# A change to a kernel

A Trainium2 kernel in raw Bass. Each change is traced through the code before it is run; then its result is given, and at the end why.

## The inputs

From the reference program:

~~~python
kernel_name = 'mk_dlrm_tower_d1_rec_r8_e66ad3'
~~~

The reference program's inputs, by name, type and shape:

~~~text
r_dense_features: float32 [2048, 128]
ids: int32 [2048, 26]
tbl_0: float32 [12500, 128]
tbl_1: float32 [1250, 128]
tbl_2: float32 [1250, 128]
tbl_3: float32 [1250, 128]
tbl_4: float32 [1000, 128]
tbl_5: float32 [1000, 128]
tbl_6: float32 [1250, 128]
tbl_7: float32 [12500, 128]
tbl_8: float32 [12500, 128]
tbl_9: float32 [125000, 128]
tbl_10: float32 [12500, 128]
tbl_11: float32 [1000, 128]
tbl_12: float32 [1250, 128]
tbl_13: float32 [1000, 128]
tbl_14: float32 [12500, 128]
tbl_15: float32 [12500, 128]
tbl_16: float32 [1000, 128]
tbl_17: float32 [1250, 128]
tbl_18: float32 [1000, 128]
tbl_19: float32 [12500, 128]
tbl_20: float32 [1000, 128]
tbl_21: float32 [1250, 128]
tbl_22: float32 [1000, 128]
tbl_23: float32 [1000, 128]
tbl_24: float32 [12500, 128]
tbl_25: float32 [1250, 128]
W_top1: float32 [607, 512]
b_top1: float32 [512]
W_top2: float32 [512, 256]
b_top2: float32 [256]
W_top3: float32 [256, 1]
~~~

## The kernel

This version passes the check below.

~~~python
from contextlib import ExitStack
import concourse.bass as bass
from concourse import mybir
F32 = mybir.dt.float32
I32 = mybir.dt.int32
U32 = mybir.dt.uint32
F32R = mybir.dt.float32r
ALU = mybir.AluOpType
ACT = mybir.ActivationFunctionType
B, D, F = 2048, 128, 26
C = F + 1
T = 128
PAIR = 2 * T
NP = B // PAIR
N1, N2 = 512, 256
QUAD = 4
GS = T // 4
COLS = 2
EACH = 4 // COLS
WIDE = 128 // COLS
BLK = EACH * C
BLKC = EACH * F
GB = 8
NG = GS // GB
NH = NG // 2
RISE = WIDE * (COLS - 1) + BLK
HALF = C // 2
RPC = 9
KP = RPC * HALF
NCH = C * HALF // KP
M1, M2 = N1 // 128, N2 // 128
SEL = 9
VS = 1000
VC = -(-VS // 128)
VP = VS // VC
SPRAY = VP // 16 * 16
STAGES = 2 * BLKC * GS // (VC * D)
RING = 3
EARLY = 2
FIRST = 3
PARTS = (0, 2, 5, SEL)
NGATHER = F - SEL
QUADS = [range(k, min(k + QUAD, NGATHER)) for k in range(0, NGATHER, QUAD)]
NQ = len(QUADS)
HIGH = -(1 << 12)
def feature_order(sizes):
    last = [n for n in range(F) if sizes[n] == VS][-SEL:]
    return [n for n in range(F) if n not in last] + last
def pair_rows():
    rows = [C * p + k for p in range(C - 1) for k in range(HALF)]
    return rows + list(range(HALF, 2 * HALF))
def selections(q, first, second):
    if first:
        starts = [0] + [FIRST + p * (SEL - FIRST) // (NQ - 1) for p in range(NQ)]
        return range(starts[q], starts[q + 1])
    n, early = NQ, EARLY if second else 1
    if not second:
        q, n = q - 1, n - 1
        if q < 0:
            return range(0)
    return range(early + q * (SEL - early) // n, early + (q + 1) * (SEL - early) // n)
def program(nc, x_t, ids, ids_t, tables, w_dense, w_pairs, b1, w2, b2, w3, out):
    ctx = ExitStack()
    with ctx:
        def sb(name, shape, dt=F32):
            return ctx.enter_context(nc.sbuf_tensor(name, shape, dt))
        def ps(name):
            return ctx.enter_context(nc.psum_tensor(name, [128, 512], F32))
        def sem(name):
            return ctx.enter_context(nc.semaphore(name))
        square = nc.dram_tensor("square", (C * F, PAIR), F32, kind="Internal").ap()
        ident = sb("ident", [128, 128])
        index = sb("index", [T, 2 * NP * F], I32)
        rows = [sb(f"rows{a}", [T, NGATHER, D]) for a in range(2)]
        feats = [sb(f"feats{a}", [D, GS, 4, C]) for a in range(2)]
        both_prods = sb("prods", [128, 2 * BLKC * GS])
        prods = [both_prods[:, a * BLKC * GS:(a + 1) * BLKC * GS].rearrange("p (c g) -> p c g", c=BLKC)
                 for a in range(2)]
        piece = [both_prods[:, k * VC * D:(k + 1) * VC * D].rearrange("p (c d) -> p c d", c=VC)
                 for k in range(STAGES)]
        pairs = sb("pairs", [KP, NCH, PAIR])
        ids_all = [sb(f"ids_all{b}", [128, SEL, PAIR], I32) for b in range(2)]
        row_of = sb("row_of", [128, VC], I32)
        onehot = [sb(f"onehot{k}", [128, VC, PAIR], F32R) for k in range(RING)]
        high = [sb(f"high{k}", [128, VC, D], F32R) for k in range(SEL)]
        low = [sb(f"low{k}", [128, VC, D], F32R) for k in range(SEL)]
        dense = sb("dense", [D, B])
        h1 = sb("h1", [128, M1, PAIR])
        h2 = sb("h2", [128, M2, PAIR])
        wdense = sb("wdense", [D, N1])
        wagain = h1.rearrange("p m s -> p (m s)")[:, 0:N1]
        wpairs = sb("wpairs", [KP, NCH, N1])
        w2s = sb("w2s", [128, M1, N2])
        w3s = sb("w3s", [128, M2])
        b1s = sb("b1s", [128, M1])
        b2s = sb("b2s", [128, M2])
        y = sb("y", [T, B // T])
        p_turn = [ps(f"p_turn{k}") for k in range(2)]
        p_pair = ctx.enter_context(nc.psum_tensor("p_gram", [128, 2, 512], F32))
        p_gram = [p_pair[:, k, :] for k in range(2)]
        masked = p_pair.rearrange("p b (c d) -> p (b c) d", d=D)
        p_sel = [ps(f"p_sel{k}") for k in range(2)]
        p_mlp = ps("p_mlp")
        p_rows = ps("p_rows")
        def bank1(m, tail):
            return (p_turn + p_sel)[m] if tail else p_mlp
        def bank2(m, tail):
            return p_gram[m] if tail else p_mlp
        s_zero = sem("s_zero")
        s_ident = sem("s_ident")
        s_row_of = sem("s_row_of")
        s_rows_kept = sem("s_rows_kept")
        s_dense = sem("s_dense")
        s_weights = sem("s_weights")
        s_wdense = sem("s_wdense")
        s_table = [sem(f"s_table{k}") for k in range(SEL)]
        s_masked = sem("s_masked")
        s_high = sem("s_high")
        s_low = sem("s_low")
        s_index = sem("s_index")
        s_rows = [[sem(f"s_rows{a}_{q}") for q in range(NQ)] for a in range(2)]
        s_turned = sem("s_turned")
        s_feats = sem("s_feats")
        s_fdense = sem("s_fdense")
        s_ids_all = [sem(f"s_ids_all{b}") for b in range(2)]
        s_first_ids = [sem(f"s_first_ids{n}") for n in range(len(PARTS) - 2)] + [s_ids_all[0]]
        s_onehot = sem("s_onehot")
        s_sel = sem("s_sel")
        s_fsel = sem("s_fsel")
        s_gram = sem("s_gram")
        s_prods = sem("s_prods")
        s_stored = [sem(f"s_stored{a}") for a in range(2)]
        s_pairs = sem("s_pairs")
        s_last = [sem(f"s_last{c}") for c in range(NCH)]
        s_h1 = sem("s_h1")
        s_h1r = sem("s_h1r")
        s_h2 = sem("s_h2")
        s_h2r = sem("s_h2r")
        s_y = sem("s_y")
        s_yr = sem("s_yr")
        s_out = sem("s_out")
        s_passed = sem("s_passed")
        def store_quarter(queue, a, js):
            for j in js:
                dst = square.rearrange("(f g) s -> f g s", g=F)
                lo = a * T + j * GS
                at, part = WIDE * (j // EACH) + C * (j % EACH), F * (j % EACH)
                queue.dma_start(dst[:, :, lo:lo + GS], prods[a][at:at + C, part:part + F, :]).then_inc(s_stored[a], 16)
        def load_chunks(queue, tiles, chunks):
            at, n = tiles[0] * T, len(tiles) * T
            for c in chunks:
                done = s_last[min(c, NCH - 1)] if tiles == (1,) else s_pairs
                k = min(RPC, C - 1 - c * RPC)
                if c < NCH:
                    src = bass.AP(square.tensor, C * RPC * c * PAIR + at,
                                  [[C * PAIR, k], [PAIR, HALF], [1, n]])
                    queue.dma_start(pairs[0:k * HALF, c, at:at + n], src).then_inc(done, 16)
                else:
                    src = bass.AP(square.tensor, HALF * PAIR + at, [[PAIR, HALF], [1, n]])
                    queue.dma_start(pairs[KP - HALF:KP, NCH - 1, at:at + n], src).then_inc(done, 16)
        block = ctx.enter_context(nc.Block())
        @block.sync
        def _(sp):
            def load_ids_all(i, b):
                src = ids_t[bass.ds(i, 1), :].to_broadcast([128, SEL * PAIR])
                sp.dma_start(ids_all[b].rearrange("p k s -> p (k s)"), src).then_inc(s_ids_all[b], 16)
            def load_first_ids(n):
                ks = slice(PARTS[n], PARTS[n + 1])
                src = ids_t[0:1, ks.start * PAIR:ks.stop * PAIR].to_broadcast([128, (ks.stop - ks.start) * PAIR])
                sp.dma_start(ids_all[0][:, ks, :].rearrange("p k s -> p (k s)"), src)\
                  .then_inc(s_first_ids[n], 16)
            def load_weights():
                sp.dma_start(wdense[:, :], w_dense[0, :, :]).then_inc(s_weights, 16)
                sp.dma_start(wagain, w_dense[1, :, :]).then_inc(s_weights, 16)
                sp.dma_start(wpairs[:, :, :], w_pairs.rearrange("c p n -> p c n")).then_inc(s_weights, 16)
                sp.dma_start(w2s[:, :, :], w2.rearrange("(k p) n -> p k n", p=128)).then_inc(s_weights, 16)
                sp.dma_start(w3s[:, :], w3).then_inc(s_weights, 16)
                sp.dma_start(b1s[:, :], b1).then_inc(s_weights, 16)
                sp.dma_start(b2s[:, :], b2).then_inc(s_weights, 16)
            sp.dma_start(index[:, :], ids).then_inc(s_index, 16)
            load_first_ids(0)
            for k in range(SEL):
                t = tables[F - 1 - k].rearrange("(p c) d -> p c d", c=VC)
                raw = piece[k % STAGES]
                if k >= STAGES:
                    sp.wait_ge(s_low, k - STAGES + 1)
                for p in (slice(0, SPRAY), slice(SPRAY, VP)):
                    sp.dma_start(raw[p, :, :], t[p, :, :]).then_inc(s_table[k], 16)
                if k < 2:
                    load_first_ids(k + 1)
                if k == 4:
                    load_ids_all(1, 1)
                if k == 1:
                    sp.dma_start(dense[:, 0:PAIR], x_t[:, 0:PAIR]).then_inc(s_dense, 16)
            def store(i, a, first=False, js=range(4)):
                sp.wait_ge(s_prods, (2 * i + a + 1) * NG)
                sp.sem_inc(s_passed, 1)
                if a == 0 and not first:
                    sp.wait_ge(s_pairs, 64 * i)
                store_quarter(sp, a, js)
            def read_back(i, tiles, first=False, chunks=range(NCH + 1)):
                for a in tiles:
                    sp.wait_ge(s_stored[a], 64 * i + 64)
                    sp.sem_inc(s_passed, 1)
                if not first:
                    sp.wait_ge(s_h1, M1 * i)
                load_chunks(sp, tiles, chunks)
            def pair(i, b, first=False, second=False, last=False, late=False):
                if not first:
                    store(i - 1, 1, first=second)
                    read_back(i - 1, (0, 1), first=second)
                if first:
                    sp.dma_start(dense[:, PAIR:B], x_t[:, PAIR:B]).then_inc(s_dense, 16)
                store(i, 0, first=first)
                if not (last or late):
                    sp.wait_ge(s_onehot, SEL * (i + 1))
                    sp.sem_inc(s_passed, 1)
                    load_ids_all(i + 2, b)
                if first:
                    load_weights()
                if last:
                    read_back(i, (0,))
            pair(0, 0, first=True)
            pair(1, 1, second=True)
            with sp.Fori(1, NP // 2 - 1) as h:
                for b in range(2):
                    pair(2 * h + b, b)
            pair(NP - 2, 0, late=True)
            pair(NP - 1, 1, last=True)
            store(NP - 1, 1, js=(0, 1))
            read_back(NP - 1, (1,), chunks=(0, 1))
            sp.wait_ge(s_yr, NP + 1)
            sp.dma_start(out, y[:, :]).then_inc(s_out, 16)
            sp.wait_ge(s_out, 16)
        @block.gpsimd
        def _(pool):
            def pair(i, first=False):
                for a in range(2):
                    for q, quad in enumerate(QUADS):
                        if not first:
                            pool.wait_ge(s_turned, NQ * (2 * i - 2 + a) + q + 1)
                            pool.sem_inc(s_passed, 1)
                        for f in quad:
                            pool.indirect_dma_start(
                                out=rows[a][:, f, :], out_offset=None, in_=tables[f],
                                in_offset=bass.IndirectOffsetOnAxis(
                                    ap=index[:, (2 * i + a) * F + f:(2 * i + a) * F + f + 1].bitcast(U32), axis=0),
                            ).then_inc(s_rows[a][q], 16)
            pool.iota(row_of[:, :], pattern=[[1, VC]], base=0, channel_multiplier=VC).then_inc(s_row_of, 1)
            pool.wait_ge(s_zero, 1)
            pool.affine_select(out=ident[:, :], in_=ident[:, :], compare_op=ALU.not_equal, fill=1.0,
                               base=0, pattern=[[-1, 128]], channel_multiplier=1).then_inc(s_ident, 1)
            pool.wait_ge(s_index, 16)
            pair(0, first=True)
            for i in range(1, NP):
                pair(i)
        @block.tensor
        def _(pe):
            def turn(i, a, q, first=False):
                n = NQ * (2 * i + a) + q
                quad = QUADS[q]
                pe.wait_ge(s_rows[a][q], 16 * len(quad) * (i + 1))
                if not (first and a == 0 and q < 2):
                    pe.wait_ge(s_feats, n - 1)
                for k, f in enumerate(quad):
                    mm = pe.transpose(p_turn[(NQ * a + q) % 2][:, k * T:k * T + T], rows[a][:, f, :],
                                      ident[:, :])
                mm.then_inc(s_turned, 1)
            def select(i, k, first=False, second=False):
                n = SEL * i + k
                pe.wait_ge(s_onehot, n + 1)
                if first or second:
                    pe.wait_ge(s_high, k + 1)
                    pe.wait_ge(s_low, k + 1)
                if not (first and k < 2):
                    pe.wait_ge(s_fsel, n - 1 if SEL % 2 == 0 or k > 0 else n)
                for c in range(VC):
                    hot = onehot[k % RING][0:VP, c, :]
                    for part in (high, low):
                        mm = pe.matmul(p_sel[k % 2][:, 0:PAIR], part[k][0:VP, c, :], hot,
                                       start=(c == 0 and part is high),
                                       stop=(c == VC - 1 and part is low))
                mm.then_inc(s_sel, 1)
            def gram(i, a, banks):
                t = 2 * i + a
                if 0 in banks:
                    pe.wait_ge(s_feats, NQ * (t + 1))
                    pe.wait_ge(s_fsel, SEL * (i + 1))
                    pe.wait_ge(s_fdense, t + 1)
                for b in banks:
                    n = NG * t + b
                    if not (isinstance(n, int) and n < 2):
                        pe.wait_ge(s_prods, n - 1)
                    for k in range(GB):
                        for tile in range(COLS):
                            js = slice(EACH * tile, EACH * tile + EACH)
                            group = feats[a][:, GB * b + k, js, :].rearrange("d j f -> d (j f)")
                            mm = pe.matmul(p_gram[b % 2][WIDE * tile:WIDE * tile + BLK, BLKC * k:BLKC * k + BLKC], group,
                                           feats[a][:, GB * b + k, js, 1:C], start=True, stop=True)
                    mm.then_inc(s_gram, 1)
            def layer1(i, m, first=False):
                if m >= 1:
                    pe.wait_ge(s_h1r, M1 * i + m)
                elif not first:
                    pe.wait_ge(s_yr, i)
                cols = slice(128 * m, 128 * m + 128)
                pe.matmul(bank1(m, False)[:, 0:PAIR], wdense[:, cols], dense[:, bass.ds(i * PAIR, PAIR)],
                          start=True, stop=False)
                if m == 0:
                    pe.wait_ge(s_pairs, 64 * (i + 1))
                for c in range(NCH):
                    mm = pe.matmul(bank1(m, False)[:, 0:PAIR], wpairs[:, c, cols], pairs[:, c, :],
                                   start=False, stop=(c == NCH - 1))
                mm.then_inc(s_h1, 1)
            def layer1_dense(tile):
                for m in range(M1):
                    pe.matmul(bank1(m, True)[:, 0:T], wdense[:, 128 * m:128 * m + 128],
                              dense[:, tile * T:tile * T + T], start=True, stop=False)
            def layer1_pairs(own, last=False):
                for c in range(NCH):
                    if last:
                        pe.wait_ge(s_last[c], 32 if c == NCH - 1 else 16)
                    elif c == 0:
                        pe.wait_ge(s_pairs, 64 * NP)
                    for m in range(M1):
                        mm = pe.matmul(bank1(m, True)[:, 0:T], wpairs[:, c, 128 * m:128 * m + 128],
                                       pairs[:, c, own], start=False, stop=(c == NCH - 1))
                        if c == NCH - 1:
                            mm.then_inc(s_h1, 1)
            def layer2(u, own, blocks=range(M2), tail=False):
                if not tail:
                    pe.wait_ge(s_h1r, M1 * (u + 1))
                for m in blocks:
                    if not tail and m >= 1:
                        pe.wait_ge(s_h2r, M2 * u + m)
                    for k in range(M1):
                        if tail and m == 0:
                            pe.wait_ge(s_h1r, M1 * u + k + 1)
                        mm = pe.matmul(bank2(m, tail)[:, 0:own.stop - own.start],
                                       w2s[:, k, 128 * m:128 * m + 128], h1[:, k, own],
                                       start=(k == 0), stop=(k == M1 - 1))
                    mm.then_inc(s_h2, 1)
            def layer3(u, own):
                for a in range(own.start // T, own.stop // T):
                    for k in range(M2):
                        if a == own.start // T and (k == 0 or own.stop - own.start == T):
                            pe.wait_ge(s_h2r, M2 * u + (k + 1 if own.stop - own.start == T else M2))
                        mm = pe.matmul(p_mlp[:, a:a + 1], h2[:, k, a * T:a * T + T], w3s[:, k:k + 1],
                                       start=(k == 0), stop=(k == M2 - 1))
                mm.then_inc(s_y, 1)
            both = slice(0, PAIR)
            def pair(i, first=False, second=False, last=False):
                if second:
                    gram(0, 1, range(NG))
                for q in range(NQ):
                    if first:
                        for k in selections(q, first, second):
                            select(i, k, first, second)
                    turn(i, 0, q, first)
                    if q < 2 and not (first or second):
                        gram(i - 1, 1, range(NH * q, NH * q + (NH + 1) // 2))
                        if q == 0:
                            select(i, 0)
                        gram(i - 1, 1, range(NH * q + (NH + 1) // 2, NH * q + NH))
                    for k in selections(q, first, second) if not first else ():
                        select(i, k, first, second)
                if second:
                    pe.wait_ge(s_weights, 112)
                    pe.wait_ge(s_wdense, 1)
                    pe.wait_ge(s_dense, 32)
                for q in range(NQ):
                    turn(i, 1, q, first)
                    if q < 2:
                        for m in range(2 * q, 2 * q + 2):
                            if not first:
                                layer1(i - 1, m, first=second)
                            gram(i, 0, range(NH * m // 2, NH * (m + 1) // 2))
                    if first and q < EARLY:
                        select(1, q, second=True)
                    if q in (2, 3) and not first:
                        layer2(i - 1, both, (q - 2,))
                    if q == NQ - 1 and not (first or last):
                        layer3(i - 1, both)
            pe.wait_ge(s_ident, 1)
            pair(0, first=True)
            pair(1, second=True)
            with pe.Fori(2, NP - 1) as i:
                pair(i)
            pair(NP - 1, last=True)
            gram(NP - 1, 1, range(NG))
            layer1_dense(2 * (NP - 1))
            layer3(NP - 2, both)
            layer1_pairs(slice(0, T))
            pe.wait_ge(s_prods, 2 * NP * NG)
            layer2(NP - 1, slice(0, T), tail=True)
            layer1_dense(2 * NP - 1)
            pe.wait_ge(s_yr, NP - 1)
            layer3(NP - 1, slice(0, T))
            layer1_pairs(slice(T, PAIR), last=True)
            layer2(NP, slice(T, PAIR), tail=True)
            pe.wait_ge(s_yr, NP)
            layer3(NP, slice(T, PAIR))
        @block.scalar
        def _(act):
            def keep(i, a, q, first=False):
                quad = QUADS[q]
                act.wait_ge(s_turned, NQ * (2 * i + a) + q + 1)
                dst = feats[a][:, :, :, 1 + quad[0]:1 + quad[-1] + 1].rearrange("d g j f -> d f j g")
                src = p_turn[(NQ * a + q) % 2][:, 0:len(quad) * T].rearrange("d (f j g) -> d f j g", j=4, g=GS)
                nc.scalar.activation(dst, src, ACT.Copy).then_inc(s_feats, 1)
            def high_bits(k):
                act.wait_ge(s_masked, k + 1)
                nc.scalar.activation(high[k][0:VP, :, :], masked[0:VP, :, :], ACT.Copy).then_inc(s_high, 1)
            def keep_dense(i, a):
                src = dense[:, bass.ds((2 * i + a) * T, T)].rearrange("d (j g) -> d j g", j=4)
                nc.scalar.activation(feats[a][:, :, :, 0].rearrange("d g j -> d j g"), src,
                                     ACT.Copy).then_inc(s_fdense, 1)
            def keep_selected(i, k, first=False):
                f = C - 1 - k
                if k == 0 and not first:
                    act.wait_ge(s_gram, NG * 2 * i)
                act.wait_ge(s_sel, SEL * i + k + 1)
                for a in range(2):
                    src = p_sel[k % 2][:, a * T:a * T + T].rearrange("d (j g) -> d j g", j=4)
                    ins = nc.scalar.activation(feats[a][:, :, :, f].rearrange("d g j -> d j g"), src, ACT.Copy)
                ins.then_inc(s_fsel, 1)
            def keep_prods(i, a, banks, first=False):
                t = 2 * i + a
                if first:
                    act.wait_ge(s_low, SEL)
                if banks[0] == 0 and not first:
                    act.wait_ge(s_stored[a], 64 * i)
                for b in banks:
                    act.wait_ge(s_gram, NG * t + b + 1)
                    src = p_gram[b % 2][0:RISE, 0:GB * BLKC].rearrange("p (g c) -> p c g", g=GB)
                    nc.scalar.activation(prods[a][0:RISE, :, GB * b:GB * b + GB], src, ACT.Copy)\
                      .then_inc(s_prods, 1)
            def pair(i, first=False, second=False):
                if not first:
                    act.wait_ge(s_gram, NG * (2 * i - 1))
                keep_dense(i, 0)
                if second:
                    keep_prods(0, 1, range(NG), first=True)
                for q in range(NQ):
                    if first:
                        for k in selections(q, first, second):
                            if k + 2 < SEL:
                                high_bits(k + 2)
                            keep_selected(i, k, first)
                    keep(i, 0, q, first)
                    if not (first or second) and q < 2:
                        keep_prods(i - 1, 1, range(NH * q, NH * q + NH))
                    if second and q == 0:
                        for k in range(EARLY):
                            keep_selected(i, k)
                    if q == 1 and not (first or second):
                        keep_selected(i, 0)
                    for k in selections(q, first, second) if not first else ():
                        keep_selected(i, k, first)
                keep_dense(i, 1)
                for q in range(NQ):
                    keep(i, 1, q, first)
                    if q < 2:
                        keep_prods(i, 0, range(NH * q, NH * q + NH), first=first)
            for k in range(2):
                high_bits(k)
            act.wait_ge(s_dense, 16)
            pair(0, first=True)
            act.wait_ge(s_dense, 32)
            pair(1, second=True)
            with act.Fori(2, NP) as i:
                pair(i)
            keep_prods(NP - 1, 1, range(NG))
            act.wait_ge(s_prods, 2 * NP * NG)
            store_quarter(act, 1, (2, 3))
            act.wait_ge(s_stored[1], 64 * NP)
            load_chunks(act, (1,), (2, 3))
        @block.vector
        def _(dve):
            def split_high(k):
                dve.wait_ge(s_table[k], 32)
                if k > 0:
                    dve.wait_ge(s_low, k)
                raw = piece[k % STAGES]
                nc.vector.tensor_scalar(masked[0:VP, :, :].bitcast(I32), raw[0:VP, :, :].bitcast(I32),
                                        HIGH, None, ALU.bitwise_and).then_inc(s_masked, 1)
            def split_low(k):
                dve.wait_ge(s_masked, k + 1)
                dve.wait_ge(s_high, k + 1)
                raw = piece[k % STAGES]
                nc.vector.tensor_tensor(low[k][0:VP, :, :], raw[0:VP, :, :], masked[0:VP, :, :],
                                        ALU.subtract).then_inc(s_low, 1)
            def make_onehot(i, b, k, first=False):
                if first and k in PARTS:
                    dve.wait_ge(s_first_ids[PARTS.index(k)], 16)
                elif k == 0:
                    dve.wait_ge(s_ids_all[b], 16 * (i // 2 + 1) if isinstance(i, int) else 8 * (i - b) + 16)
                if k >= RING:
                    dve.wait_ge(s_sel, SEL * i + k - RING + 1)
                elif k == 0 and not first:
                    dve.wait_ge(s_sel, SEL * i)
                at = ids_all[b][:, k, :]
                at = bass.AP(at.tensor, at.offset, [list(at.ap[0]), [0, VC], [1, PAIR]])
                of = p_rows[:, 0:VC].bitcast(I32)
                of = bass.AP(of.tensor, of.offset, [list(of.ap[0]), [1, VC], [0, PAIR]])
                nc.vector.tensor_tensor(onehot[k % RING][:, :, :], at, of, ALU.is_equal).then_inc(s_onehot, 1)
            def relu1(u, own, m, tail=False):
                dve.wait_ge(s_h1, M1 * u + m + 1)
                nc.vector.tensor_scalar(h1[:, m, own], bank1(m, tail)[:, 0:own.stop - own.start],
                                        b1s[:, m:m + 1], 0.0, ALU.add, ALU.max).then_inc(s_h1r, 1)
            def relu2(u, own, m, tail=False):
                dve.wait_ge(s_h2, M2 * u + m + 1)
                nc.vector.tensor_scalar(h2[:, m, own], bank2(m, tail)[:, 0:own.stop - own.start],
                                        b2s[:, m:m + 1], 0.0, ALU.add, ALU.max).then_inc(s_h2r, 1)
            def result(u, tile, own):
                own = slice(own.start // T, own.stop // T)
                dve.wait_ge(s_y, u + 1)
                nc.vector.tensor_copy(y[:, bass.ds(tile, own.stop - own.start)], p_mlp[:, own])\
                         .then_inc(s_yr, 1)
            nc.vector.memset(ident[:, :], 0.0).then_inc(s_zero, 1)
            dve.wait_ge(s_row_of, 1)
            nc.vector.tensor_copy(p_rows[:, 0:VC].bitcast(I32), row_of[:, :]).then_inc(s_rows_kept, 1)
            dve.wait_ge(s_rows_kept, 1)
            make_onehot(0, 0, 0, first=True)
            for k in range(SEL):
                split_high(k)
                if k + 1 < SEL:
                    make_onehot(0, 0, k + 1, first=True)
                split_low(k)
            def pair(i, b, second=False, last=False):
                own = slice(0, PAIR)
                for k in range(RING, SEL):
                    make_onehot(i, b, k)
                if second:
                    dve.wait_ge(s_weights, 112)
                    nc.vector.tensor_tensor(wdense[:, :], wdense[:, :], wagain, ALU.add)\
                             .then_inc(s_wdense, 1)
                for m in range(M1):
                    relu1(i - 1, own, m)
                    if m % 2 == 1 and not last:
                        make_onehot(i + 1, 1 - b, m // 2)
                for m in range(M2):
                    relu2(i - 1, own, m)
                result(i - 1, 2 * (i - 1), own)
                if not last:
                    for k in range(M1 // 2, RING):
                        make_onehot(i + 1, 1 - b, k)
            for k in range(RING):
                make_onehot(1, 1, k)
            pair(1, 1, second=True)
            with dve.Fori(1, NP // 2 - 1) as h:
                for b in range(2):
                    pair(2 * h + b, b)
            pair(NP - 2, 0)
            pair(NP - 1, 1, last=True)
            for a in range(2):
                own = slice(a * T, a * T + T)
                for m in range(M1):
                    relu1(NP - 1 + a, own, m, tail=True)
                for m in range(M2):
                    relu2(NP - 1 + a, own, m, tail=True)
                result(NP - 1 + a, 2 * (NP - 1) + a, own)
def kernel(**inputs):
    import numpy as np
    import concourse.bacc as bacc
    from concourse.bass_utils import run_bass_kernel_spmd
    w1 = np.asarray(inputs["W_top1"])
    order = feature_order([inputs[f"tbl_{n}"].shape[0] for n in range(F)])
    place = [0] + [1 + n for n in order]
    f, g = np.triu_indices(C, k=1)
    row_of = {(int(p), int(q)): D + n for n, (p, q) in enumerate(zip(f, g))}
    rows = [row_of[tuple(sorted((place[r // F], place[r % F + 1])))] for r in pair_rows()]
    ids = np.asarray(inputs["ids"])[:, order]
    arrays = {
        "in_x_t": np.ascontiguousarray(np.asarray(inputs["r_dense_features"]).T),
        "in_ids": np.ascontiguousarray(ids.reshape(2 * NP, T, F).transpose(1, 0, 2).reshape(T, 2 * NP * F)),
        "in_ids_t": np.ascontiguousarray(ids.T[:F - 1 - SEL:-1].reshape(SEL, NP, PAIR).transpose(1, 0, 2)
                                         .reshape(NP, SEL * PAIR)),
        "in_w_dense": np.ascontiguousarray(np.stack([w1[0:D], w1[D + len(f):]])),
        "in_w_pairs": np.ascontiguousarray(w1[rows].reshape(NCH, KP, N1)),
        "in_b1": np.ascontiguousarray(np.asarray(inputs["b_top1"]).reshape(M1, 128).T),
        "in_w2": np.ascontiguousarray(inputs["W_top2"]),
        "in_b2": np.ascontiguousarray(np.asarray(inputs["b_top2"]).reshape(M2, 128).T),
        "in_w3": np.ascontiguousarray(np.asarray(inputs["W_top3"]).reshape(M2, 128).T),
    }
    for n in range(F):
        arrays[f"in_table_{n}"] = np.ascontiguousarray(inputs[f"tbl_{order[n]}"])
    nc = bacc.Bacc("TRN2", target_bir_lowering=False, num_devices=1)
    ap = {k: nc.dram_tensor(k, a.shape, mybir.dt.from_np(a.dtype), kind="ExternalInput").ap()
          for k, a in arrays.items()}
    out = nc.dram_tensor("out_y", (T, B // T), F32, kind="ExternalOutput").ap()
    program(nc, ap["in_x_t"], ap["in_ids"], ap["in_ids_t"], [ap[f"in_table_{n}"] for n in range(F)],
            ap["in_w_dense"], ap["in_w_pairs"], ap["in_b1"], ap["in_w2"], ap["in_b2"], ap["in_w3"],
            out)
    r = run_bass_kernel_spmd(nc, [arrays], core_ids=[0])
    return np.ascontiguousarray(r.results[0]["out_y"].T).reshape(B, 1)
~~~

## The check

Each version is built for the chip and then run in the instruction-level simulator with its race detector on. The run must end, and the outputs must be finite and agree with the reference within bounds. A version can fail by a data race, a semaphore race, a deadlock, NaN or inf, wrong values, a read of memory that it has not written, or a refusal by the build. The simulator fills memory that was never written with NaN and refuses most reads of bytes that still belong to an earlier tile.

## Change 1, to the kernel above

~~~diff
--- before.py
+++ after.py
@@ -34,7 +34,8 @@
 VC = -(-VS // 128)
 VP = VS // VC
 SPRAY = VP // 16 * 16
-STAGES = 2 * BLKC * GS // (VC * D)
+RAW = 6
+ORDER = list(range(RAW, SEL)) + list(range(RAW))
 RING = 3
 EARLY = 2
 FIRST = 3
@@ -76,9 +77,13 @@
         both_prods = sb("prods", [128, 2 * BLKC * GS])
         prods = [both_prods[:, a * BLKC * GS:(a + 1) * BLKC * GS].rearrange("p (c g) -> p c g", c=BLKC)
                  for a in range(2)]
-        piece = [both_prods[:, k * VC * D:(k + 1) * VC * D].rearrange("p (c d) -> p c d", c=VC)
-                 for k in range(STAGES)]
-        pairs = sb("pairs", [KP, NCH, PAIR])
+        pairs_h2 = sb("pairs_h2", [128, (NCH + M2) * PAIR])
+        pairs = pairs_h2[0:KP, 0:NCH * PAIR].rearrange("p (c s) -> p c s", c=NCH)
+        h2 = pairs_h2[:, NCH * PAIR:].rearrange("p (m s) -> p m s", m=M2)
+        weights = sb("weights", [128, (NCH + 1) * N1 + M1 * N2])
+        wpairs = weights[0:KP, 0:NCH * N1].rearrange("p (c n) -> p c n", c=NCH)
+        wdense = weights[:, NCH * N1:(NCH + 1) * N1]
+        w2s = weights[:, (NCH + 1) * N1:].rearrange("p (k n) -> p k n", k=M1)
         ids_all = [sb(f"ids_all{b}", [128, SEL, PAIR], I32) for b in range(2)]
         row_of = sb("row_of", [128, VC], I32)
         onehot = [sb(f"onehot{k}", [128, VC, PAIR], F32R) for k in range(RING)]
@@ -86,19 +91,20 @@
         low = [sb(f"low{k}", [128, VC, D], F32R) for k in range(SEL)]
         dense = sb("dense", [D, B])
         h1 = sb("h1", [128, M1, PAIR])
-        h2 = sb("h2", [128, M2, PAIR])
-        wdense = sb("wdense", [D, N1])
-        wagain = h1.rearrange("p m s -> p (m s)")[:, 0:N1]
-        wpairs = sb("wpairs", [KP, NCH, N1])
-        w2s = sb("w2s", [128, M1, N2])
+        masked = h1.rearrange("p m s -> p (m s)").rearrange("p (c d) -> p c d", c=VC)
+        wagain = pairs_h2[:, NCH * PAIR:]
         w3s = sb("w3s", [128, M2])
         b1s = sb("b1s", [128, M1])
         b2s = sb("b2s", [128, M2])
         y = sb("y", [T, B // T])
+        spare = sb("spare", [128, VC * D])
+        homes = [both_prods[:, k * VC * D:(k + 1) * VC * D] for k in range(3)]
+        homes += [pairs_h2[:, 0:VC * D], weights[:, 0:VC * D], weights[:, VC * D:2 * VC * D],
+                  weights[:, 2 * VC * D:], dense[:, B - VC * D:], spare[:, :]]
+        piece = [homes[ORDER.index(k)].rearrange("p (c d) -> p c d", c=VC) for k in range(SEL)]
         p_turn = [ps(f"p_turn{k}") for k in range(2)]
         p_pair = ctx.enter_context(nc.psum_tensor("p_gram", [128, 2, 512], F32))
         p_gram = [p_pair[:, k, :] for k in range(2)]
-        masked = p_pair.rearrange("p b (c d) -> p (b c) d", d=D)
         p_sel = [ps(f"p_sel{k}") for k in range(2)]
         p_mlp = ps("p_mlp")
         p_rows = ps("p_rows")
@@ -112,6 +118,7 @@
         s_rows_kept = sem("s_rows_kept")
         s_dense = sem("s_dense")
         s_weights = sem("s_weights")
+        s_late = sem("s_late")
         s_wdense = sem("s_wdense")
         s_table = [sem(f"s_table{k}") for k in range(SEL)]
         s_masked = sem("s_masked")
@@ -170,28 +177,32 @@
                 sp.dma_start(ids_all[0][:, ks, :].rearrange("p k s -> p (k s)"), src)\
                   .then_inc(s_first_ids[n], 16)
             def load_weights():
+                sp.wait_ge(s_low, ORDER.index(2) + 1)
+                sp.sem_inc(s_passed, 1)
                 sp.dma_start(wdense[:, :], w_dense[0, :, :]).then_inc(s_weights, 16)
                 sp.dma_start(wagain, w_dense[1, :, :]).then_inc(s_weights, 16)
                 sp.dma_start(wpairs[:, :, :], w_pairs.rearrange("c p n -> p c n")).then_inc(s_weights, 16)
-                sp.dma_start(w2s[:, :, :], w2.rearrange("(k p) n -> p k n", p=128)).then_inc(s_weights, 16)
                 sp.dma_start(w3s[:, :], w3).then_inc(s_weights, 16)
                 sp.dma_start(b1s[:, :], b1).then_inc(s_weights, 16)
                 sp.dma_start(b2s[:, :], b2).then_inc(s_weights, 16)
+            def load_late():
+                sp.wait_ge(s_low, SEL)
+                sp.sem_inc(s_passed, 1)
+                sp.dma_start(w2s[:, :, :], w2.rearrange("(k p) n -> p k n", p=128)).then_inc(s_late, 16)
+                sp.dma_start(dense[:, B - VC * D:], x_t[:, B - VC * D:]).then_inc(s_late, 16)
             sp.dma_start(index[:, :], ids).then_inc(s_index, 16)
             load_first_ids(0)
             for k in range(SEL):
                 t = tables[F - 1 - k].rearrange("(p c) d -> p c d", c=VC)
-                raw = piece[k % STAGES]
-                if k >= STAGES:
-                    sp.wait_ge(s_low, k - STAGES + 1)
+                raw = piece[k]
                 for p in (slice(0, SPRAY), slice(SPRAY, VP)):
                     sp.dma_start(raw[p, :, :], t[p, :, :]).then_inc(s_table[k], 16)
                 if k < 2:
                     load_first_ids(k + 1)
-                if k == 4:
-                    load_ids_all(1, 1)
                 if k == 1:
                     sp.dma_start(dense[:, 0:PAIR], x_t[:, 0:PAIR]).then_inc(s_dense, 16)
+            load_ids_all(1, 1)
+            sp.dma_start(dense[:, PAIR:B - VC * D], x_t[:, PAIR:B - VC * D]).then_inc(s_dense, 16)
             def store(i, a, first=False, js=range(4)):
                 sp.wait_ge(s_prods, (2 * i + a + 1) * NG)
                 sp.sem_inc(s_passed, 1)
@@ -209,8 +220,8 @@
                 if not first:
                     store(i - 1, 1, first=second)
                     read_back(i - 1, (0, 1), first=second)
-                if first:
-                    sp.dma_start(dense[:, PAIR:B], x_t[:, PAIR:B]).then_inc(s_dense, 16)
+                if second:
+                    load_late()
                 store(i, 0, first=first)
                 if not (last or late):
                     sp.wait_ge(s_onehot, SEL * (i + 1))
@@ -266,12 +277,25 @@
                     mm = pe.transpose(p_turn[(NQ * a + q) % 2][:, k * T:k * T + T], rows[a][:, f, :],
                                       ident[:, :])
                 mm.then_inc(s_turned, 1)
+            def select_raw(k):
+                pe.wait_ge(s_table[k], 32)
+                pe.wait_ge(s_onehot, k + 1)
+                if k >= 2:
+                    pe.wait_ge(s_fsel, k - 1)
+                for c in range(VC):
+                    mm = pe.matmul(p_sel[k % 2][:, 0:PAIR], piece[k][0:VP, c, :],
+                                   onehot[k % RING][0:VP, c, :].bitcast(F32),
+                                   start=(c == 0), stop=(c == VC - 1))
+                mm.then_inc(s_sel, 1)
             def select(i, k, first=False, second=False):
                 n = SEL * i + k
+                if first and k < RAW:
+                    select_raw(k)
+                    return
                 pe.wait_ge(s_onehot, n + 1)
                 if first or second:
-                    pe.wait_ge(s_high, k + 1)
-                    pe.wait_ge(s_low, k + 1)
+                    pe.wait_ge(s_high, ORDER.index(k) + 1)
+                    pe.wait_ge(s_low, ORDER.index(k) + 1)
                 if not (first and k < 2):
                     pe.wait_ge(s_fsel, n - 1 if SEL % 2 == 0 or k > 0 else n)
                 for c in range(VC):
@@ -365,7 +389,7 @@
                     for k in selections(q, first, second) if not first else ():
                         select(i, k, first, second)
                 if second:
-                    pe.wait_ge(s_weights, 112)
+                    pe.wait_ge(s_weights, 96)
                     pe.wait_ge(s_wdense, 1)
                     pe.wait_ge(s_dense, 32)
                 for q in range(NQ):
@@ -377,6 +401,8 @@
                             gram(i, 0, range(NH * m // 2, NH * (m + 1) // 2))
                     if first and q < EARLY:
                         select(1, q, second=True)
+                    if q == 2 and second:
+                        pe.wait_ge(s_late, 32)
                     if q in (2, 3) and not first:
                         layer2(i - 1, both, (q - 2,))
                     if q == NQ - 1 and not (first or last):
@@ -409,7 +435,7 @@
                 src = p_turn[(NQ * a + q) % 2][:, 0:len(quad) * T].rearrange("d (f j g) -> d f j g", j=4, g=GS)
                 nc.scalar.activation(dst, src, ACT.Copy).then_inc(s_feats, 1)
             def high_bits(k):
-                act.wait_ge(s_masked, k + 1)
+                act.wait_ge(s_masked, ORDER.index(k) + 1)
                 nc.scalar.activation(high[k][0:VP, :, :], masked[0:VP, :, :], ACT.Copy).then_inc(s_high, 1)
             def keep_dense(i, a):
                 src = dense[:, bass.ds((2 * i + a) * T, T)].rearrange("d (j g) -> d j g", j=4)
@@ -427,7 +453,7 @@
             def keep_prods(i, a, banks, first=False):
                 t = 2 * i + a
                 if first:
-                    act.wait_ge(s_low, SEL)
+                    act.wait_ge(s_low, 3)
                 if banks[0] == 0 and not first:
                     act.wait_ge(s_stored[a], 64 * i)
                 for b in banks:
@@ -441,10 +467,11 @@
                 keep_dense(i, 0)
                 if second:
                     keep_prods(0, 1, range(NG), first=True)
+                    high_bits(4)
                 for q in range(NQ):
                     if first:
                         for k in selections(q, first, second):
-                            if k + 2 < SEL:
+                            if RAW <= k + 2 < SEL:
                                 high_bits(k + 2)
                             keep_selected(i, k, first)
                     keep(i, 0, q, first)
@@ -453,21 +480,23 @@
                     if second and q == 0:
                         for k in range(EARLY):
                             keep_selected(i, k)
+                        high_bits(5)
                     if q == 1 and not (first or second):
                         keep_selected(i, 0)
                     for k in selections(q, first, second) if not first else ():
                         keep_selected(i, k, first)
                 keep_dense(i, 1)
                 for q in range(NQ):
+                    if first and q != 3:
+                        high_bits(min(q, 3))
                     keep(i, 1, q, first)
                     if q < 2:
                         keep_prods(i, 0, range(NH * q, NH * q + NH), first=first)
-            for k in range(2):
-                high_bits(k)
             act.wait_ge(s_dense, 16)
             pair(0, first=True)
             act.wait_ge(s_dense, 32)
             pair(1, second=True)
+            act.wait_ge(s_late, 32)
             with act.Fori(2, NP) as i:
                 pair(i)
             keep_prods(NP - 1, 1, range(NG))
@@ -479,15 +508,17 @@
         def _(dve):
             def split_high(k):
                 dve.wait_ge(s_table[k], 32)
-                if k > 0:
-                    dve.wait_ge(s_low, k)
-                raw = piece[k % STAGES]
+                if k != ORDER[0]:
+                    dve.wait_ge(s_low, ORDER.index(k))
+                raw = piece[k]
                 nc.vector.tensor_scalar(masked[0:VP, :, :].bitcast(I32), raw[0:VP, :, :].bitcast(I32),
                                         HIGH, None, ALU.bitwise_and).then_inc(s_masked, 1)
             def split_low(k):
-                dve.wait_ge(s_masked, k + 1)
-                dve.wait_ge(s_high, k + 1)
-                raw = piece[k % STAGES]
+                dve.wait_ge(s_masked, ORDER.index(k) + 1)
+                dve.wait_ge(s_high, ORDER.index(k) + 1)
+                if k < RAW:
+                    dve.wait_ge(s_sel, k + 1)
+                raw = piece[k]
                 nc.vector.tensor_tensor(low[k][0:VP, :, :], raw[0:VP, :, :], masked[0:VP, :, :],
                                         ALU.subtract).then_inc(s_low, 1)
             def make_onehot(i, b, k, first=False):
@@ -521,18 +552,22 @@
             dve.wait_ge(s_row_of, 1)
             nc.vector.tensor_copy(p_rows[:, 0:VC].bitcast(I32), row_of[:, :]).then_inc(s_rows_kept, 1)
             dve.wait_ge(s_rows_kept, 1)
-            make_onehot(0, 0, 0, first=True)
-            for k in range(SEL):
+            for k in range(RAW):
+                make_onehot(0, 0, k, first=True)
+            for k in range(RAW, SEL):
                 split_high(k)
-                if k + 1 < SEL:
-                    make_onehot(0, 0, k + 1, first=True)
+                make_onehot(0, 0, k, first=True)
                 split_low(k)
             def pair(i, b, second=False, last=False):
                 own = slice(0, PAIR)
                 for k in range(RING, SEL):
+                    if second and k < RAW:
+                        split_high(k)
                     make_onehot(i, b, k)
+                    if second and k < RAW:
+                        split_low(k)
                 if second:
-                    dve.wait_ge(s_weights, 112)
+                    dve.wait_ge(s_weights, 96)
                     nc.vector.tensor_tensor(wdense[:, :], wdense[:, :], wagain, ALU.add)\
                              .then_inc(s_wdense, 1)
                 for m in range(M1):
@@ -546,7 +581,9 @@
                     for k in range(M1 // 2, RING):
                         make_onehot(i + 1, 1 - b, k)
             for k in range(RING):
+                split_high(k)
                 make_onehot(1, 1, k)
+                split_low(k)
             pair(1, 1, second=True)
             with dve.Fori(1, NP // 2 - 1) as h:
                 for b in range(2):
~~~

### Trace

**Step 1. The hunks in order.**
- Constants: `STAGES` goes; `RAW = 6`, and `ORDER` becomes [6,7,8,0,1,2,3,4,5].
- SBUF: `pairs`/`h2` share `pairs_h2`; `wpairs`/`wdense`/`w2s` share `weights`; `masked` moves from PSUM `p_pair` to `h1`; `wagain` moves to `pairs_h2[:, 768:1280]`; `spare` is new; each of nine pieces gets its own home.
- Semaphore `s_late` is new.
- SP: `load_weights` waits on `s_low`; `load_late` is new; the table loop loses its `s_low` wait; `load_ids_all(1, 1)` and the second `dense` load follow the loop directly.
- PE: `select_raw` serves k<6 of pair 0; the split waits use `ORDER.index`; weights wait is 96; a late wait is added.
- ACT: `high_bits` calls move; `keep_prods` waits for `s_low` 3; a `s_late` wait comes before the loop.
- DVE: splits of 6,7,8 run first; 0..5 move into the pair-1 phase; `split_low` waits on `s_sel`.

**Step 2. Constants and space.** VC=8, VP=125, NCH=3, M1=4, M2=2, NG=4, NQ=5. Bytes per partition: ident 512, index 1664, rows 17408, feats 27648, prods 13312, pairs_h2 5120, weights 12288, ids_all 18432, row_of 32, onehot 24576, high and low 36864 each, dense 8192, h1 4096, w3s/b1s/b2s/y 96, spare 4096. The sum is 211200. The Trainium skill's SBUF page gives about 208 KiB usable. It fits with about 1,600 to spare, which small padding of the tiny tensors does not consume.

**Step 3. Homes.** Pieces 6,7,8 take `both_prods` 0..3072. Piece 0 takes `pairs_h2` 0..1024, over pairs (0..768) and the first half of the wagain/h2 area. Pieces 1 and 2 take `weights` 0..2048 (wpairs, wdense), piece 3 takes w2s (2048..3072), piece 4 takes `dense` 1024..2048, and piece 5 takes spare. All slices are exactly 1024 words. `masked` is 4×256 = 1024 words of h1, viewed 8×128.

**Step 4. Are the homes overwritten too early?** `keep_prods(..., first=True)` waits `s_low` 3, so pieces 6,7,8 are read. `load_weights` waits `s_low` `ORDER.index(2) + 1` = 6, covering pieces 0,1,2. Their PE reads are covered as well, because `split_low` has `dve.wait_ge(s_sel, k + 1)` first. `read_back(0)` into `pairs` comes after that wait on SP. `load_late` waits `s_low` 9, covering pieces 3 and 4. Those rewrites are ordered.

**Step 5. Is `masked` reused in order?** `split_high` waits `s_low` equal to `ORDER.index(k)`, so the previous `split_low` is done, and that one waited for the matching `s_high`. The first `relu1` writes h1 after `s_h1`, whose PE chain passed `s_low` 9 in select(1,5). Ordered.

**Step 6. Deadlock in pair 0?** DVE makes onehots 0..5; onehot 5 needs `s_sel` 3. PE runs selects 0,1,2, turn, 3, turn, 4,5, turn, 6, turn, 7,8. ACT runs `high_bits(6)` before keep_selected 4, 7 before 5, and 8 before 6. DVE split_high(6) needs only table 6; onehot 6 needs `s_sel` 4, onehot 7 needs 5, onehot 8 needs 6. Select 5 needs `s_fsel` 4, given by keep_selected 3. Each wait has an earlier supplier. In the second tile loop q=0,1,2,4 give high 0,1,2,3, matching `s_high` 4,5,6,7. Select(1,0) wants `s_low` 4 after high_bits(0); select(1,1) wants 5. No cycle.

**Step 7. Deadlock in pair 1?** DVE k=3 needs `s_high` 7 (q=4 above). k=4 needs 8, supplied after keep_prods(0,1), which needs only gram(0,1). k=5's onehot needs `s_sel` 12, select(1,2), which needs `s_fsel` 10 from the two EARLY keeps that precede `high_bits(5)`. SP's `load_late` needs `s_low` 9, reached from there; PE waits `s_late` 32 only before layer2 at q=2. No cycle closes.

**Step 8. Operands.** `select_raw` reads F32 pieces and the onehot bitcast to F32, both 4-byte at partition 0, into a 256-column PSUM output. `start`/`stop` are right over eight chunks. Only rows 0:125 are read, all loaded by two DMAs (112+13) with the wait at 32. No rule quoted by the Trainium skill forbids these operands.

**Step 9. The waits that went with the removed block.** The loop lost `sp.wait_ge(s_low, k - STAGES + 1)`. What else did it order? Before, at k=8 SP waited `s_low` 6. That needs `s_high` 6, so `high_bits(5)`, which ACT issued inside `pair(0, first=True)`, after `act.wait_ge(s_dense, 16)`. Thus the second `s_dense` increment (dense PAIR:B, after the loop) could begin only once ACT had passed its wait at 16.

Now SP issues `dense[:, 0:PAIR]` with `.then_inc(s_dense, 16)` at k=1, seven further table loads with no wait, `load_ids_all(1, 1)`, and then `sp.dma_start(dense[:, PAIR:B - VC * D], ...).then_inc(s_dense, 16)`. No wait stands anywhere on SP between the two.

**Step 10. Can the wait at 16 be met by either?** ACT's `act.wait_ge(s_dense, 16)` guards `keep_dense(0, 0)`, which reads `dense[:, 0:128]`. Both DMAs may be in flight with a total of 32. The Trainium skill's DMA page says completion is not FIFO per issuing engine, and that two DMAs in flight sharing one semaphore let a wait pass on the other's increments. So 16 may include increments from the second load while part of columns 0:256 is still missing. Nothing makes the second increment wait for ACT. This is a wait that different increments can meet, and the unordered read of `dense` follows from it.

**Step 11. Remaining shared semaphores.** `s_weights` 96 is six loads, and `s_late` 32 is two, both full totals. `s_ids_all[1]`: load 3 waits for `s_onehot` 18, after its wait at 16. The first two `s_first_ids` are separate; the third is `s_ids_all[0]`, where load 2 waits for `s_onehot` 9, after DVE's wait on it. PE's `s_dense` 32 is a full total. Of the waits on `s_dense`, only the one at 16 is partial.

**Step 12. Weighing.** Space, homes, ordering of `masked` and the progress of all five engines hold. The one fault is `s_dense`: a partial wait whose separation from the second load rested on the removed `s_low` waits. It is present on every schedule as a missing order, and it is met early, at ACT's first wait. The forecast is a semaphore race on `s_dense`, with a data race on `dense` as the less likely first label.

Verdict before the run: it fails with a semaphore race (chance of passing: 10 in 100).

### Result

The version failed with a semaphore race.

~~~text
SemaphoreRace: SP (I-76) increments semaphore 104:s_dense from 16 to 32 and is not ordered after Activation (I-2966)'s wait for it >= 16, which can be met by SP (I-60) (incremented it to 16) and also by this update: on hardware the wait may pass after either.
~~~

## Trying a fix

Steps 9 and 10 found it: SP's I-60 and I-76 are the two `dense` loads on `s_dense`, and Activation's I-2966 is the wait for 16 that either can meet. A repair must give the second load its own count; that keeps SP free of waits.

~~~diff
--- before.py
+++ after.py
@@ -118,4 +118,5 @@
         s_rows_kept = sem("s_rows_kept")
         s_dense = sem("s_dense")
+        s_dense_rest = sem("s_dense_rest")
         s_weights = sem("s_weights")
         s_late = sem("s_late")
@@ -203,5 +204,5 @@
                     sp.dma_start(dense[:, 0:PAIR], x_t[:, 0:PAIR]).then_inc(s_dense, 16)
             load_ids_all(1, 1)
-            sp.dma_start(dense[:, PAIR:B - VC * D], x_t[:, PAIR:B - VC * D]).then_inc(s_dense, 16)
+            sp.dma_start(dense[:, PAIR:B - VC * D], x_t[:, PAIR:B - VC * D]).then_inc(s_dense_rest, 16)
             def store(i, a, first=False, js=range(4)):
                 sp.wait_ge(s_prods, (2 * i + a + 1) * NG)
@@ -392,5 +393,6 @@
                     pe.wait_ge(s_weights, 96)
                     pe.wait_ge(s_wdense, 1)
-                    pe.wait_ge(s_dense, 32)
+                    pe.wait_ge(s_dense, 16)
+                    pe.wait_ge(s_dense_rest, 16)
                 for q in range(NQ):
                     turn(i, 1, q, first)
@@ -495,5 +497,5 @@
             act.wait_ge(s_dense, 16)
             pair(0, first=True)
-            act.wait_ge(s_dense, 32)
+            act.wait_ge(s_dense_rest, 16)
             pair(1, second=True)
             act.wait_ge(s_late, 32)
~~~

Each of the two semaphores now receives one load and is waited for at its full 16. ACT has both counts before `pair(1, second=True)`, and PE has both before `layer1`. Columns from 1024 on stay under `s_late`. No SBUF is added, and one semaphore is. The new waits need only loads that SP issues without waiting, so they close no cycle. The remaining risk is a second fault, in the shared homes or the moved splits, that the first one hid. Chance of passing: 88 in 100.

The patched version read memory that it had not written, or went out of bounds.

~~~text
RuntimeError: Attempt to read data for psum tensor p_gram (id: 3) accessed memory that's partially uninitialized
~~~

### A second try, on top of the first

The run shows no `s_dense` race: that fault is gone, and one that it hid now shows. `gram` writes each bank of `p_gram` in two column tiles. EACH is 2, so BLK is 54 and WIDE is 64: rows 0 to 53 and 64 to 117 are written. `keep_prods` reads `p_gram[b % 2][0:RISE, 0:GB * BLKC]`, and RISE is 64 + 54 = 118, so rows 54 to 63 are read too. Before the change `masked` was a view of `p_pair`, and `split_high` wrote its rows 0 to 124 in both banks. The line that puts `masked` in `h1` took that write away. A repair must write those rows once before the first `gram`. One memset of `p_pair` does so and leaves `masked` in `h1`; splitting the read would add a copy to every bank.

~~~diff
--- before.py
+++ after.py
@@ -552,7 +552,8 @@
                          .then_inc(s_yr, 1)
             nc.vector.memset(ident[:, :], 0.0).then_inc(s_zero, 1)
+            nc.vector.memset(p_pair[:, :, :], 0.0).then_inc(s_rows_kept, 1)
             dve.wait_ge(s_row_of, 1)
             nc.vector.tensor_copy(p_rows[:, 0:VC].bitcast(I32), row_of[:, :]).then_inc(s_rows_kept, 1)
-            dve.wait_ge(s_rows_kept, 1)
+            dve.wait_ge(s_rows_kept, 2)
             for k in range(RAW):
                 make_onehot(0, 0, k, first=True)
~~~

The memset covers rows 54 to 63 of both banks, and later matmuls leave them defined. DVE waits for the full 2 before its first onehot; PE reaches `gram` only after `s_fsel` 9, which follows from those onehots, so the write is ordered. Each matmul of `gram` has `start=True`, so the zeros add nothing. Rows 54 to 63 of `prods` are never stored. No space is added. What remains is a further fault, such as an order in the shared homes. Chance of passing: 90 in 100.

The patched version passed the check.

The first try's run ends its race and shows a second fault; the last try's run passes, and the patched version was not run on a chip. The patch cures the race and keeps the change. The memset only quiets the check, since what rows 54 to 63 hold reaches no output. It adds a DVE instruction that an existing wait now also covers, and it writes whole banks although, of what `keep_prods` reads, rows 54 to 63 alone lacked a writer.

Two phrases demand too much. "must give the second load its own count": an SP wait ordered after ACT's would also do. "must write those rows once before the first `gram`": not reading them would do too.

## Why change 1 failed

The rule is the one in the message: a wait may be met by either update unless the later one is ordered after the wait, or after the update that the wait counted. The DMA page agrees: two DMAs in flight on one semaphore can fill each other's count. Before the change `sp.wait_ge(s_low, k - STAGES + 1)`, with `STAGES` = 3, gave that order from k=5 on: `s_low` 3 needed `high_bits(2)`, which ACT issued after its wait.

A chip could be harmed: by that page ACT may copy columns that have not landed. No chip was run.

The second fault's rule is the check's: memory read must in most cases have been written, as for `keep_prods`'s read of `p_gram`. The PSUM view of `masked` had met it for the rows between the two column tiles. `store_quarter` never stores those rows of `prods`, so their values reach no output.

The trace in hindsight. Right cause for the race: steps 9 and 10 decided it, and the message names the same pair.

Step 12 is false: "The one fault is `s_dense`". Step 1 notes that `masked` moves to `h1` and step 5 follows its reuse there, but no step asks what then writes the PSUM rows that it left. Curing the race alone was run, and it failed on those rows.

The pass of the patched version, with the same homes and the same waits apart from those for `dense` and the memset, bears out the orders and the progress found in steps 4 to 7, for the simulator only.

To carry over. When a change removes waits, check each semaphore with a partial wait whose later increment those waits delayed; when a scratch buffer moves, check which later reads of its old place relied on its writes.
